# A change to a kernel

A Trainium2 kernel in Tile. Each change is traced through the code before it is run; then its result is given, and at the end why.

## The inputs

From the reference program:

~~~python
kernel_name = 'mk_adj_resnorm_d1_adj_512_9267eb'
def setup_inputs(seed: int = 0):
    np.random.seed(seed)
    _w = jnp.asarray
    def _rec_inputs():
        import jax
        import jax.numpy as jnp
        _gk = jax.random.key(seed)
        x = -0.0002928 + 1 * jax.random.normal(jax.random.fold_in(_gk, 1), (16, 1024, 512), jnp.float32)
        _w = (1.0 + jnp.arange(1024, dtype=jnp.float32)) ** -0.5
        _w = _w / _w.mean()
        _pij = jnp.clip(0.00390625 * _w[:, None] * _w[None, :], 0.0, 1.0)
        _a = jax.random.uniform(jax.random.fold_in(_gk, 2), (1024, 1024)) < _pij
        _af = _a.astype(jnp.float32)
        adj = _af
        return x, adj
    x, adj = _rec_inputs()
    def _L0_gnn_setup():
        import jax, jax.numpy as jnp
        import numpy as np
        B, N, D, H = (4, 2048, 512, 8)
        HD = D // H
        key = jax.random.key(seed)
        ks = jax.random.split(key, 10)
        x = jax.random.normal(ks[0], (B, N, D), dtype=jnp.float32)
        adj = (jax.random.uniform(ks[1], (N, N)) < 0.1).astype(jnp.float32)
        s = 1.0 / np.sqrt(D)
        Wq = jax.random.normal(ks[2], (D, D), dtype=jnp.float32) * s
        Wk = jax.random.normal(ks[3], (D, D), dtype=jnp.float32) * s
        Wv = jax.random.normal(ks[4], (D, D), dtype=jnp.float32) * s
        Wo = jax.random.normal(ks[5], (D, D), dtype=jnp.float32) * s
        bq = jnp.zeros((D,), jnp.float32)
        bk = jnp.zeros((D,), jnp.float32)
        bv = jnp.zeros((D,), jnp.float32)
        bo = jnp.zeros((D,), jnp.float32)
        return {'x': x, 'adj': adj, 'Wq': Wq, 'bq': bq, 'Wk': Wk, 'bk': bk, 'Wv': Wv, 'bv': bv, 'Wo': Wo, 'bo': bo}
    _L0_gnn_all = _L0_gnn_setup()
    _L0_gnn_in = {k: v for k, v in _L0_gnn_all.items() if k in ('Wq', 'bq', 'Wk', 'bk', 'Wv', 'bv', 'Wo', 'bo', )}
    del _L0_gnn_all
    return {
        "x": x,
        "adj": adj,
        "L0_gnn_Wq": _L0_gnn_in["Wq"],
        "L0_gnn_bq": _L0_gnn_in["bq"],
        "L0_gnn_Wk": _L0_gnn_in["Wk"],
        "L0_gnn_bk": _L0_gnn_in["bk"],
        "L0_gnn_Wv": _L0_gnn_in["Wv"],
        "L0_gnn_bv": _L0_gnn_in["bv"],
        "L0_gnn_Wo": _L0_gnn_in["Wo"],
        "L0_gnn_bo": _L0_gnn_in["bo"],
    }
~~~

## The kernel

This version passes the check below.

~~~python
from contextlib import ExitStack
import concourse.bass as bass
import concourse.tile as tile
from concourse import mybir
from concourse.bass import ds, ts
from concourse.masks import make_identity
from concourse._compat import with_exitstack
F32 = mybir.dt.float32
BF16 = mybir.dt.bfloat16
I32 = mybir.dt.int32
AF = mybir.ActivationFunctionType
OP = mybir.AluOpType
AX = mybir.AxisListType
HEADS = 8
EPS = 1e-5
NEG = 1e9
LIMIT = 28.0
OWN = (7, 3, 3, 1, 1, 2, 2, 2)
BLOCKS = (5, 2, 1, 2, 2, 1, 1, 1)
DEGREE = (80, 16, 16, 16, 16, 16, 16, 16)
AHEAD = 8
KG_BUFS, QG_BUFS, QT_BUFS, PV_BUFS = 8, 4, 3, 5
NO_ROW = 65536.0
LAZY = 2
ROWS = 3
EARLY = 10
LEAD_IN = 34
EDGES_FROM = (-33, -20, -16, -12, -8, -4, 1, 6)
PRODUCT = 0.86
SUM = 0.87
TRANSPOSE = 0.44
LEAD_SHARE = 3.45
P = 128
def tile_general(tc, ident, W, wk, wv, bias_qk, bo_bc, x, adj, out):
    nc = tc.nc
    B, N, D = x.shape
    HD = D // HEADS
    NPAIR = D // P
    NT = N // P
    HALF = N // 2
    scale = 1.0 / HD ** 0.5
    with tc.tile_pool(name="gwork", bufs=1) as work, tc.tile_pool(name="gsmall", bufs=2) as small, \
            tc.tile_pool(name="gpsum", bufs=1, space=bass.MemoryType.PSUM) as psum:
        W = dict(W)
        for name, w in (("k", wk), ("v", wv)):
            W[name] = work.tile([P, NPAIR, D], F32, name=f"g_w{name}")
            nc.sync.dma_start(W[name], w.rearrange("(c p) e -> p c e", p=P))
        neg_half = work.tile([P, 1], F32, name="g_neg_half")
        nc.gpsimd.memset(neg_half, -0.5)
        with tc.For_i(0, B, 1) as b:
            xs = work.tile([P, NT, D], F32, name="g_x")
            nc.sync.dma_start(xs, x[ds(b, 1), :, :].rearrange("o (t p) d -> p (o t) d", p=P))
            xT = work.tile([P, NPAIR, N], F32, name="g_xT")
            for c in range(NPAIR):
                p = psum.tile([P, 2, HALF], F32, tag="g_big", name=f"g_pxT_{c}", bufs=3)
                for t in range(NT):
                    nc.tensor.transpose(p[:, t // 4, ts(t % 4, P)], xs[:, t, ts(c, P)], ident)
                nc.vector.tensor_copy(xT[:, c, :], p.rearrange("p a n -> p (a n)"))
            v = work.tile([P, NT, D], F32, name="g_v")
            for t in range(NT):
                p = psum.tile([P, 2, HALF], F32, tag="g_big", name=f"g_pv_{t}", bufs=3)
                for c in range(NPAIR):
                    nc.tensor.matmul(p[:, 0, :], xT[:, c, ts(t, P)], W["v"][:, c, :], start=(c == 0), stop=(c == NPAIR - 1))
                nc.scalar.copy(v[:, t, :], p[:, 0, :])
            oT = work.tile([P, NPAIR, N], F32, name="g_oT")
            for hp in range(NPAIR):
                qk = []
                for i, name in enumerate("qk"):
                    p = psum.tile([P, 2, HALF], F32, tag="g_big", name=f"g_p{name}_{hp}", bufs=3)
                    for c in range(NPAIR):
                        for n in range(2):
                            nc.tensor.matmul(
                                p[:, n, :], W[name][:, c, ts(hp, P)], xT[:, c, ts(n, HALF)],
                                start=(c == 0), stop=(c == NPAIR - 1),
                            )
                    s = work.tile([P, N], F32, tag=f"g_{name}T", name=f"g_{name}T_{hp}")
                    k = i * NPAIR + hp
                    nc.vector.tensor_scalar(
                        s, p.rearrange("p a n -> p (a n)"), bias_qk[:, k:k + 1], scale if i == 0 else 1.0,
                        op0=OP.add, op1=OP.mult,
                    )
                    qk.append(s)
                q, k = qk
                for qt in range(NT):
                    m = work.tile([P, N], F32, tag="g_m", name=f"g_m_{hp}_{qt}", bufs=2)
                    nc.sync.dma_start(m, adj[ds(qt * P, P), :])
                    nc.gpsimd.tensor_scalar(m, m, -1.0, NEG, op0=OP.add, op1=OP.mult)
                    av = psum.tile([P, P], F32, tag="g_av", name=f"g_av_{hp}_{qt}")
                    for h in range(2):
                        sc = psum.tile([P, 2, HALF], F32, tag="g_big", name=f"g_sc_{hp}_{qt}_{h}", bufs=3)
                        for n in range(2):
                            nc.tensor.matmul(
                                sc[:, n, :], q[ts(h, HD), ts(qt, P)], k[ts(h, HD), ts(n, HALF)], start=True, stop=True
                            )
                        e = work.tile([P, N], F32, tag="g_e", name=f"g_e_{hp}_{qt}_{h}", bufs=2)
                        st = small.tile([P, 3], F32, name="g_st")
                        nc.vector.tensor_tensor_reduce(
                            out=e, in0=sc.rearrange("p a n -> p (a n)"), in1=m,
                            scale=-1.0, scalar=3.0e38, op0=OP.add, op1=OP.min, accum_out=st[:, 0:1],
                        )
                        nc.scalar.activation(e, e, AF.Exp, bias=st[:, 0:1], scale=-1.0, accum_out=st[:, 1:2])
                        nc.vector.reciprocal(st[:, 2:3], st[:, 1:2])
                        nc.vector.tensor_scalar(e, e, st[:, 2:3], None, op0=OP.mult)
                        pt = psum.tile([P, 2, HALF], F32, tag="g_big", name=f"g_pt_{hp}_{qt}_{h}", bufs=3)
                        for t in range(NT):
                            nc.tensor.transpose(pt[:, t // 4, ts(t % 4, P)], e[:, ts(t, P)], ident)
                        eT = work.tile([P, NT, P], F32, tag="g_eT", name=f"g_eT_{hp}_{qt}_{h}", bufs=2)
                        nc.scalar.copy(eT.rearrange("p t q -> p (t q)"), pt.rearrange("p a n -> p (a n)"))
                        for t in range(NT):
                            nc.tensor.matmul(
                                av[ts(h, HD), :], v[:, t, ds(hp * P + h * HD, HD)], eT[:, t, :],
                                start=(t == 0), stop=(t == NT - 1),
                            )
                    nc.vector.tensor_copy(oT[:, hp, ts(qt, P)], av)
            for t in range(NT):
                p = psum.tile([P, 2, HALF], F32, tag="g_big", name=f"g_po_{t}", bufs=3)
                for c in range(NPAIR):
                    nc.tensor.matmul(p[:, 0, :], oT[:, c, ts(t, P)], W["o"][:, c, :], start=(c == 0), stop=(c == NPAIR - 1))
                y = xs[:, t, :]
                nc.vector.tensor_tensor(y, p[:, 0, :], y, op=OP.add)
                nc.vector.tensor_tensor(y, y, bo_bc, op=OP.add)
                stats = small.tile([P, nc.vector.BN_STATS_DIM], F32, name="g_stats")
                mv = small.tile([P, nc.vector.BN_AGGR_DIM], F32, name="g_mv")
                nc.vector.bn_stats(stats, y)
                nc.vector.bn_aggr(mv, stats)
                rstd = small.tile([P, 1], F32, name="g_rstd")
                nc.vector.tensor_scalar(rstd, mv[:, 1:2], EPS, None, op0=OP.add)
                nc.gpsimd.tensor_tensor(rstd, rstd, neg_half, op=OP.pow)
                nc.vector.tensor_scalar(y, y, mv[:, 0:1], rstd, op0=OP.subtract, op1=OP.mult)
            nc.sync.dma_start(out[ds(b, 1), :, :].rearrange("o (t p) d -> p (o t) d", p=P), xs)
@with_exitstack
def kernel_body(
    ctx: ExitStack,
    tc: tile.TileContext,
    x: bass.AP,
    adj: bass.AP,
    wq: bass.AP,
    bq: bass.AP,
    wk: bass.AP,
    bk: bass.AP,
    wv: bass.AP,
    bv: bass.AP,
    wo: bass.AP,
    bo: bass.AP,
    out: bass.AP,
):
    nc = tc.nc
    B, N, D = x.shape
    HD = D // HEADS
    NPAIR = D // P
    NT = N // P
    HALF = N // 2
    HD2 = D // 2
    scale = 1.0 / HD ** 0.5
    assert N == 1024 and D == 512 and HD == 64 and max(BLOCKS) <= NT
    NS = sum(BLOCKS)
    NB = NS + sum(OWN)
    first = [sum(BLOCKS[:t]) for t in range(NT)]
    own = [sum(OWN[:t]) for t in range(NT)]
    const = ctx.enter_context(tc.tile_pool(name="const", bufs=1))
    ident = const.tile([P, P], F32, name="ident")
    make_identity(nc, ident)
    W = {}
    for name in "qo":
        W[name] = const.tile([P, NPAIR, D], F32, name=f"w{name}")
    bias_qk = const.tile([P, 2 * NPAIR], F32, name="bias_qk")
    bo_bc = const.tile([P, D], F32, name="bo_bc")
    flag = const.tile([1, 1], I32, name="flag")
    def broadcast(t, v):
        nc.scalar.dma_start(t, bass.AP(tensor=v.tensor, offset=v.offset, ap=[[0, P], [1, D]]))
    def load_w(t, w):
        nc.scalar.dma_start(t, w.rearrange("(c p) e -> p c e", p=P))
    with ExitStack() as main:
        one = main.enter_context(tc.tile_pool(name="one", bufs=1))
        work = main.enter_context(tc.tile_pool(name="work", bufs=1))
        small = main.enter_context(tc.tile_pool(name="small", bufs=4))
        psum = main.enter_context(tc.tile_pool(name="psum", bufs=1, space=bass.MemoryType.PSUM))
        dram = main.enter_context(tc.tile_pool(name="dram", bufs=1, space=bass.MemoryType.DRAM))
        def fill_psum(name):
            return psum.tile([P, HALF], F32, tag="fill", name=name, bufs=4)
        neg_half = one.tile([P, 1], F32, name="neg_half")
        nc.gpsimd.memset(neg_half, -0.5)
        neg_one = one.tile([P, 1], F32, name="neg_one")
        nc.gpsimd.memset(neg_one, -1.0)
        mean = one.tile([P, 1], F32, name="mean")
        nc.gpsimd.memset(mean, 1.0 / N)
        place = one.tile([P, N], F32, name="place")
        nc.gpsimd.iota(place, pattern=[[1, N]], base=1, channel_multiplier=0, allow_small_or_imprecise_dtypes=True)
        placed = one.tile([P, max(BLOCKS)], F32, name="placed")
        nc.gpsimd.iota(placed, pattern=[[P, max(BLOCKS)]], base=1, channel_multiplier=1, allow_small_or_imprecise_dtypes=True)
        query = one.tile([P, NT], F32, name="query")
        nc.gpsimd.iota(query, pattern=[[P, NT]], base=0, channel_multiplier=1, allow_small_or_imprecise_dtypes=True)
        before = one.tile([P, P], F32, name="before")
        bq_bc = one.tile([P, D], F32, name="bq_bc")
        bk_norm = one.tile([P, 1], F32, name="bk_norm")
        B11, B21, B22, T1, T2, T3, T4 = (
            one.tile([P, 2, D], F32, name=name) for name in ("b11", "b21", "b22", "t1", "t2", "t3", "t4")
        )
        B12 = [None]
        sums = one.tile([P, NS, P], F32, name="sums")
        key_row = one.tile([P, NB], I32, name="key_row")
        query_row = one.tile([P, NS], I32, name="query_row")
        absent = one.tile([P, NB - NS], F32, name="absent")
        check = one.tile([P, 2 * NT], F32, name="check")
        gmax = one.tile([P, 2 * B], F32, name="gmax")
        kv_rows = [dram.tile([N + 1, 2 * D], F32, name=f"kv_rows_{i}") for i in range(ROWS)]
        q_rows = [dram.tile([N, D], F32, name=f"q_rows_{i}") for i in range(ROWS)]
        zero = work.tile([1, D], F32, tag="q", name="zero", bufs=2)
        nc.gpsimd.memset(zero, 0.0)
        bias_rows = one.tile([2 * NPAIR, P], F32, name="bias_rows")
        bv_rows = one.tile([NPAIR, P], F32, name="bv_rows")
        def loads():
            load_w(W["q"], wq)
            broadcast(bq_bc, bq)
            nc.vector.tensor_scalar(bq_bc, bq_bc, scale, None, op0=OP.mult)
            yield
            B12[0] = work.tile([P, 2, D], F32, tag="kv", name="b12", bufs=5)
            load_w(B11, wk[0:HD2, :])
            load_w(B21, wk[HD2:D, :])
            load_w(B12[0], wv[0:HD2, :])
            load_w(B22, wv[HD2:D, :])
            for _ in range(3):
                yield
            load_w(W["o"], wo)
            for i in range(ROWS):
                nc.scalar.dma_start(kv_rows[i][N:N + 1, 0:D], zero)
            nc.vector.tensor_scalar(before, place[:, 0:P], -1.0, query[:, 0:1], op0=OP.add, op1=OP.is_gt)
            yield
            nc.vector.tensor_tensor(T1, B12[0], B11, op=OP.subtract)
            yield
            nc.vector.tensor_tensor(T2, B22, T1, op=OP.subtract)
            yield
            nc.vector.tensor_tensor(T3, B22, B12[0], op=OP.subtract)
            nc.vector.tensor_tensor(T4, B21, T2, op=OP.subtract)
            yield
            broadcast(bo_bc, bo)
            nc.scalar.dma_start(bias_rows[0:NPAIR, :], bq.rearrange("(c p) -> c p", p=P))
            nc.scalar.dma_start(bias_rows[NPAIR:, :], bk.rearrange("(c p) -> c p", p=P))
            nc.scalar.dma_start(bv_rows, bv.rearrange("(c p) -> c p", p=P))
        def bias_setup():
            bk_bc = work.tile([P, D], F32, tag="y", name="bk_bc", bufs=4)
            broadcast(bk_bc, bk)
            yield
            n8 = small.tile([P, HEADS], F32, name="bk_norms")
            nc.vector.tensor_tensor(bk_bc, bk_bc, bk_bc, op=OP.mult)
            nc.vector.tensor_reduce(n8, bk_bc.rearrange("p (h d) -> p h d", d=HD), axis=AX.X, op=OP.add)
            nc.vector.tensor_reduce(bk_norm, n8, axis=AX.X, op=OP.max)
            yield
            pb = fill_psum("pb")
            nc.tensor.transpose(pb[:, 0:2 * NPAIR], bias_rows, ident[:2 * NPAIR, :2 * NPAIR])
            nc.tensor.transpose(pb[:, 2 * NPAIR:3 * NPAIR], bv_rows, ident[:NPAIR, :NPAIR])
            yield
            nc.vector.tensor_copy(bias_qk, pb[:, 0:2 * NPAIR])
            bv_col = one.tile([P, NPAIR], F32, name="bv_col")
            nc.vector.tensor_copy(bv_col, pb[:, 2 * NPAIR:3 * NPAIR])
            bvb = work.tile([P, NPAIR, P], F32, tag="y", name="bvb", bufs=4)
            nc.vector.tensor_copy(bvb, bv_col[:, :, None].to_broadcast([P, NPAIR, P]))
            yield
            pb = fill_psum("pb3")
            for c in range(NPAIR):
                nc.tensor.matmul(pb, bvb[:, c, :], W["o"][:, c, :], start=(c == 0), stop=(c == NPAIR - 1))
            yield
            nc.vector.tensor_tensor(bo_bc, pb, bo_bc, op=OP.add)
        now, plan, rest, urgent = [0], {}, {}, []
        def later(k, fn):
            plan.setdefault(now[0] + k, []).append(fn)
        def later_last(k, fn):
            rest.setdefault(now[0] + k, []).append(fn)
        def edges(t):
            nb, J, K = BLOCKS[t], DEGREE[t], OWN[t]
            a = work.tile([P, N], F32, tag="kv", name=f"a_{t}", bufs=5)
            nc.sync.dma_start(a, adj[ds(t * P, P), :])
            for _ in range(3):
                yield
            v = work.tile([P, N], F32, tag="kv", name=f"codes_{t}", bufs=5)
            nc.gpsimd.tensor_tensor(v, a, place[:, 0:N], op=OP.mult)
            st = small.tile([P, 4], F32, name="est")
            deg, end, lim, off = (st[:, i:i + 1] for i in range(4))
            kl = small.tile([P, J + 2], F32, tag=f"kl{J}", name=f"kl_{t}", bufs=2)
            kr = small.tile([P, max(OWN)], F32, tag="kr", name=f"kr_{t}", bufs=2)
            yield
            nc.scalar.activation(a, a, AF.Copy, accum_out=deg)
            nc.scalar.activation(a, a, AF.Square, bias=neg_one, scale=2.0)
            nc.scalar.activation(a, a, AF.Square, bias=neg_one, accum_out=check[:, t:t + 1])
            yield
            for r in range(J // 8):
                nc.vector.max(out=kl[:, ts(r, 8)], in_=v)
                if r < J // 8 - 1:
                    nc.vector.scalar_tensor_tensor(
                        v, v, kl[:, r * 8 + 7:r * 8 + 8], v, op0=OP.is_lt, op1=OP.mult
                    )
                    yield
            nc.vector.tensor_scalar(off, kl[:, 0:1], 0.0, N + 1.0, op0=OP.is_le, op1=OP.mult)
            nc.vector.tensor_tensor(kl[:, 0:1], kl[:, 0:1], off, op=OP.add)
            rows, missing = kr[:, 0:K], absent[:, own[t]:own[t] + K]
            nc.vector.tensor_scalar(rows, kl[:, 0:K], -1.0, float(N), op0=OP.add, op1=OP.min)
            nc.vector.tensor_scalar(missing, rows, 0.0, None, op0=OP.is_lt)
            yield
            nc.vector.scalar_tensor_tensor(
                key_row[:, NS + own[t]:NS + own[t] + K], missing, NO_ROW, rows, op0=OP.mult, op1=OP.max
            )
            nc.vector.tensor_scalar(missing, missing, -NEG, None, op0=OP.mult)
            nc.vector.tensor_scalar(deg, deg, -float(K), 0.0, op0=OP.add, op1=OP.max)
            yield
            po = fill_psum(f"poff_{t}")
            nc.tensor.matmul(po[:, 0:1], before, deg, start=True, stop=True)
            yield
            nc.vector.tensor_copy(off, po[:, 0:1])
            nc.vector.tensor_scalar(kl[:, J:J + 1], po[:, 0:1], -float(K), None, op0=OP.add)
            nc.vector.tensor_copy(kl[:, J + 1:J + 2], query[:, t:t + 1])
            nc.vector.tensor_tensor(end, off, deg, op=OP.add)
            nc.vector.tensor_scalar(lim, end, -float(nb * P), 0.0, op0=OP.add, op1=OP.max)
            nc.vector.scalar_tensor_tensor(
                check[:, NT + t:NT + t + 1], deg, float(K - J), lim, op0=OP.add, op1=OP.max
            )
            of = work.tile([P, max(BLOCKS) * P], F32, tag="of", name=f"of_{t}", bufs=1)
            o, span = of[:, 0:nb * P], place[:, 0:nb * P]
            nc.vector.tensor_scalar(o, span, off, None, op0=OP.is_gt)
            nc.vector.scalar_tensor_tensor(o, span, end, o, op0=OP.is_le, op1=OP.mult)
            yield
            step = min(nb, HALF // (J + 2))
            assert step * J <= D
            for i0 in range(0, nb, step):
                n = min(step, nb - i0)
                g0 = first[t] + i0
                pg = fill_psum(f"pe_{t}_{i0}")
                g = pg[:, 0:n * (J + 2)].rearrange("p (n j) -> p n j", n=n)
                for i in range(n):
                    nc.tensor.matmul(g[:, i, :], of[:, ts(i0 + i, P)], kl, start=True, stop=True)
                yield
                e = small.tile([P, 2, n], F32, tag=f"ee{n}", name=f"ee_{t}_{i0}", bufs=2)
                m = work.tile([P, D], F32, tag="qk", name=f"em_{t}_{i0}", bufs=2)[:, 0:n * J].rearrange("p (n j) -> p n j", n=n)
                nc.vector.tensor_tensor(e[:, 0, :], placed[:, i0:i0 + n], g[:, :, J], op=OP.subtract)
                nc.vector.tensor_tensor(
                    m, place[:, None, 0:J].to_broadcast([P, n, J]), e[:, 0, :, None].to_broadcast([P, n, J]),
                    op=OP.is_equal,
                )
                nc.vector.tensor_tensor(m, g[:, :, 0:J], m, op=OP.mult)
                nc.vector.tensor_reduce(e[:, 1, :], m, axis=AX.X, op=OP.add)
                nc.vector.tensor_scalar(e[:, 1, :], e[:, 1, :], -1.0, None, op0=OP.add)
                nc.vector.tensor_scalar(e[:, 0, :], e[:, 1, :], 0.0, NO_ROW, op0=OP.is_lt, op1=OP.mult)
                nc.vector.tensor_tensor(key_row[:, g0:g0 + n], e[:, 1, :], e[:, 0, :], op=OP.max)
                nc.vector.tensor_copy(query_row[:, g0:g0 + n], g[:, :, J + 1])
            for i0 in range(0, nb, 4):
                n = min(4, nb - i0)
                pt = fill_psum(f"pof_{t}_{i0}")
                for i in range(n):
                    nc.tensor.transpose(pt[:, ts(i, P)], of[:, ts(i0 + i, P)], ident)
                yield
                nc.scalar.copy(
                    sums[:, first[t] + i0:first[t] + i0 + n, :], pt[:, 0:n * P].rearrange("p (n q) -> p n q", n=n)
                )
        X, XT, SX, KV, VSUM, NRM, Y, OT, PS = {}, {}, {}, {}, {}, {}, {}, {}, {}
        set_up = {}
        def load_x(b, t):
            if b < B:
                X[b, t] = work.tile([P, D], F32, tag="x", name=f"x_{b}_{t}", bufs=3)
                nc.sync.dma_start(X[b, t], x[b, ds(t * P, P), :])
        def transpose_x(b, t):
            def pe():
                xs = X.pop((b, t))
                p = fill_psum(f"pxT_{b}_{t}")
                for c in range(NPAIR):
                    nc.tensor.transpose(p[:, ts(c, P)], xs[:, ts(c, P)], ident)
                def out():
                    XT[b, t] = work.tile([P, D], F32, tag="xT", name=f"xT_{b}_{t}", bufs=4)
                    nc.scalar.copy(XT[b, t], p)
                    n = b * NT + t + 3
                    load_x(n // NT, n % NT)
                    if t % 2 and (b, t) != (0, 1):
                        later(1, combine)
                def combine():
                    s = [work.tile([P, HD2], F32, tag=f"s{i}", name=f"s{i}_{b}_{t}", bufs=1 + i // 4) for i in (1, 2, 3, 4)]
                    x0, x1 = XT[b, t - 1], XT[b, t]
                    nc.vector.tensor_tensor(s[0], x1[:, 0:HD2], x1[:, HD2:D], op=OP.add)
                    nc.vector.tensor_tensor(s[2], x0[:, 0:HD2], x1[:, 0:HD2], op=OP.subtract)
                    nc.vector.tensor_tensor(s[1], s[0], x0[:, 0:HD2], op=OP.subtract)
                    nc.vector.tensor_tensor(s[3], x0[:, HD2:D], s[1], op=OP.subtract)
                    SX[b, t // 2] = s
                later(1, out)
            return [(TRANSPOSE, pe, None)]
        def product(name, lhs, w, out):
            def unit(c):
                if c == 0:
                    PS[name] = fill_psum(name)
                p = PS[name]
                nc.tensor.matmul(p, lhs()[:, ts(c, P)], w[:, c, :], start=(c == 0), stop=(c == NPAIR - 1))
                if c == NPAIR - 1:
                    del PS[name]
                    later(1, lambda: out(p))
            return [(PRODUCT, lambda c=c: unit(c), None) for c in range(NPAIR)]
        def norm(b, t, i, s):
            if t == 0 and i == 0:
                NRM[b] = work.tile([P, 2, NT, HEADS], F32, tag="nrm", name=f"nrm_{b}", bufs=2)
            for h in range(HEADS):
                sq = work.tile([P, HD], F32, tag="sq", name=f"sq_{b}_{t}_{i}_{h}", bufs=2)
                nc.scalar.activation(sq, s[:, ts(h, HD)], AF.Square, accum_out=NRM[b][:, i, t, h:h + 1])
        def pair(b, j):
            tt = 2 * j, 2 * j + 1
            R = {}
            def new_kv(i):
                KV[b, tt[i]] = work.tile([P, 2 * D], F32, tag="kv", name=f"kv_{b}_{tt[i]}", bufs=5)
                return KV[b, tt[i]]
            def out_q(i, p):
                assert gathered[0] >= NB * (b - ROWS + 1)
                q = work.tile([P, D], F32, tag="q", name=f"q_{b}_{tt[i]}", bufs=2)
                nc.vector.scalar_tensor_tensor(q, p, scale, bq_bc, op0=OP.mult, op1=OP.add)
                nc.sync.dma_start(q_rows[b % ROWS][ds(tt[i] * P, P), :], q)
                later_last(1, lambda: norm(b, tt[i], 0, q))
            def out_k(i, p):
                kv = new_kv(i)
                nc.scalar.copy(kv[:, 0:D], p)
                later_last(1, lambda: norm(b, tt[i], 1, kv[:, 0:D]))
            def out_v(i, p):
                nc.scalar.copy(KV[b, tt[i]][:, D:], p)
                send(i)
            def send(i):
                kv = KV[b, tt[i]]
                nc.sync.dma_start(kv_rows[b % ROWS][ds(tt[i] * P, P), :], kv)
                R["sent"] = R.get("sent", 0) + 1
                if R["sent"] == 2:
                    later(1, add_v)
                    if j == NT // 2 - 1:
                        later(2, lambda: urgent.append(mean_pe))
            def add_v():
                kv = [KV.pop((b, t))[:, D:] for t in tt]
                if j == 0:
                    VSUM[b] = work.tile([P, D], F32, tag="vsum", name=f"vsum_{b}", bufs=1)
                    nc.vector.tensor_tensor(VSUM[b], kv[0], kv[1], op=OP.add)
                else:
                    for v in kv:
                        nc.vector.tensor_tensor(VSUM[b], VSUM[b], v, op=OP.add)
            def mean_pe():
                p = fill_psum(f"pm_{b}")
                nc.tensor.matmul(p[0:1, :], mean, VSUM.pop(b), start=True, stop=True)
                def out():
                    m = work.tile([1, D], F32, tag="q", name=f"mean_{b}", bufs=2)
                    nc.scalar.copy(m, p[0:1, :])
                    nc.sync.dma_start(kv_rows[b % ROWS][N:N + 1, D:], m)
                    set_up[b] = True
                    nrm = NRM.pop(b)
                    for i in range(2):
                        nc.vector.tensor_reduce(
                            gmax[:, i * B + b:i * B + b + 1], nrm[:, i, :, :], axis=AX.XY, op=OP.max
                        )
                later(1, out)
            def lhs(i):
                return lambda: XT[b, tt[i]]
            q0, q1 = (product(f"pq_{b}_{tt[i]}", lhs(i), W["q"], lambda p, i=i: out_q(i, p)) for i in range(2))
            n = b * NT + 2 * j + 2
            xt = [u for t in (n, n + 1) if t < B * NT for u in transpose_x(t // NT, t % NT)]
            if (b, j) == (0, 0):
                def plain(i, name, top, bottom, out):
                    def unit(c):
                        if c == 0:
                            PS[name] = fill_psum(name)
                        w = top() if c < 2 else bottom
                        nc.tensor.matmul(PS[name], XT[b, tt[i]][:, ts(c, P)], w[:, c % 2, :], start=(c == 0), stop=(c == 3))
                        if c == 3:
                            p = PS.pop(name)
                            later(1, lambda: out(i, p))
                    return [(PRODUCT, lambda c=c: unit(c), None) for c in range(NPAIR)]
                units = q0 + q1 + xt
                for i in range(2):
                    units += plain(i, f"pk_{i}", lambda: B11, B21, out_k)
                for i in range(2):
                    units += plain(i, f"pv_{i}", lambda: B12[0], B22, out_v)
                return units
            def a(i, h):
                return XT[b, tt[i]][:, ts(h, HD2)]
            def unit(bank, left, right, first, after, need):
                def pe():
                    if first:
                        R[bank] = fill_psum(f"p{bank}_{b}_{j}") if bank[0] == "p" else psum.tile(
                            [P, HALF], F32, tag=bank, name=f"{bank}_{b}_{j}", bufs=1
                        )
                    l = left()
                    for c in range(2):
                        nc.tensor.matmul(
                            R[bank], l[:, ts(c, P)], right[:, c, :], start=(first and c == 0), stop=(c == 1),
                            skip_group_check=True,
                        )
                    later(1, after)
                return [(2 * PRODUCT, pe, lambda: (need is None or need in R) and (b, j) in SX)]
            def temp(name):
                R[name] = work.tile([P, D], F32, tag=name, name=f"{name}_{b}_{j}", bufs=1)
                return R[name]
            def out_e():
                nc.scalar.copy(temp("e"), R["x"])
            def out_w():
                nc.vector.tensor_tensor(temp("w"), R["p6"], R["e"], op=OP.add)
            def out_g():
                nc.vector.tensor_tensor(temp("g"), R["p7"], R["w"], op=OP.add)
            def out_k1():
                kv = KV[b, tt[1]]
                nc.vector.tensor_tensor(kv[:, 0:D], R["p4"], R["g"], op=OP.add)
                send(1)
                later_last(1, lambda: norm(b, tt[1], 1, kv[:, 0:D]))
            def out_v1():
                nc.vector.tensor_tensor(new_kv(1)[:, D:], R["z"], R["g"], op=OP.add)
                R["v1"] = True
            def out_v0():
                nc.vector.tensor_tensor(KV[b, tt[0]][:, D:], R["z"], R["w"], op=OP.add)
                send(0)
            def s(i):
                return lambda: SX[b, j][i - 1]
            units = []
            units += unit("x", lambda: a(0, 0), B11, True, out_e, None)
            units += unit("p6", s(2), T2, True, out_w, None)
            units += q0
            units += unit("x", lambda: a(0, 1), B21, False, lambda: out_k(0, R["x"]), "e")
            units += unit("p7", s(3), T3, True, out_g, None)
            units += xt
            units += unit("z", s(1), T1, True, out_v1, None)
            units += q1
            units += unit("p4", lambda: a(1, 1), T4, True, out_k1, None)
            units += unit("z", s(4), B22, False, out_v0, "v1")
            return units
        loaded = {}
        def load_y(b, t):
            Y[b, t] = work.tile([P, D], F32, tag="y", name=f"y_{b}_{t}", bufs=4)
            loaded[b, t] = now[0]
            nc.sync.dma_start(Y[b, t], x[b, ds(t * P, P), :])
            later(2, lambda: nc.gpsimd.tensor_tensor(Y[b, t], Y[b, t], bo_bc, op=OP.add))
        def finish(b, t):
            def out(p):
                OT.pop((b, t))
                y = Y[b, t]
                st = small.tile([P, 5], F32, name="stats", bufs=6)
                nc.vector.scalar_tensor_tensor(y, p, 1.0, y, op0=OP.mult, op1=OP.add, accum_out=st[:, 0:1])
                def centre():
                    nc.vector.tensor_scalar(st[:, 1:2], st[:, 0:1], -1.0 / D, None, op0=OP.mult)
                def spread():
                    sq = work.tile([P, D], F32, tag="ysq", name=f"ysq_{b}_{t}", bufs=1)
                    nc.scalar.activation(sq, y, AF.Square, bias=st[:, 1:2], accum_out=st[:, 2:3])
                def root():
                    nc.gpsimd.tensor_scalar(st[:, 2:3], st[:, 2:3], 1.0 / D, EPS, op0=OP.mult, op1=OP.add)
                    nc.gpsimd.tensor_tensor(st[:, 3:4], st[:, 2:3], neg_half, op=OP.pow)
                    nc.gpsimd.tensor_tensor(st[:, 4:5], st[:, 3:4], st[:, 1:2], op=OP.mult)
                def norm_out():
                    nc.scalar.activation(y, y, AF.Identity, bias=st[:, 4:5], scale=st[:, 3:4])
                    nc.sync.dma_start(out_ap[b, ds(t * P, P), :], y)
                    del Y[b, t]
                later(1, centre)
                later_last(1, spread)
                later(2, root)
                later_last(4, norm_out)
            out_ap = out_dram
            return product(f"po_{b}_{t}", lambda: OT[b, t], W["o"], out)
        KG, QG, PV, PSUM, QT = {}, {}, {}, {}, {}
        blocks = [(b, t, i) for b in range(B) for t in range(NT) for i in range(OWN[t] + BLOCKS[t])]
        def gather(n):
            b, t, i = blocks[n]
            if i == 0:
                QT[b, t] = work.tile([P, D], F32, tag="qt", name=f"qt_{b}_{t}", bufs=QT_BUFS)
                nc.sync.dma_start(QT[b, t], q_rows[b % ROWS][ds(t * P, P), :])
            if i < OWN[t]:
                g = NS + own[t] + i
            else:
                g = first[t] + i - OWN[t]
                QG[n] = work.tile([P, D], F32, tag="qg", name=f"qg_{n}", bufs=QG_BUFS)
                nc.gpsimd.indirect_dma_start(
                    out=QG[n], out_offset=None, in_=q_rows[b % ROWS],
                    in_offset=bass.IndirectOffsetOnAxis(ap=query_row[:, g:g + 1], axis=0),
                )
            KG[n] = work.tile([P, 2 * D], F32, tag="kvg", name=f"kvg_{n}", bufs=KG_BUFS)
            nc.gpsimd.indirect_dma_start(
                out=KG[n], out_offset=None, in_=kv_rows[b % ROWS],
                in_offset=bass.IndirectOffsetOnAxis(ap=key_row[:, g:g + 1], axis=0),
                bounds_check=N, oob_is_err=False,
            )
        S = {}
        QK = {}
        def products(n):
            b, t, i = blocks[n]
            if i < OWN[t]:
                q = QT[b, t] if i < OWN[t] - 1 else QT.pop((b, t))
            else:
                q = QG.pop(n)
            QK[n] = work.tile([P, D], F32, tag="qk", name=f"qk_{n}", bufs=2)
            nc.vector.tensor_tensor(QK[n], q, KG[n][:, 0:D], op=OP.mult)
        def scores(n):
            S[n] = small.tile([P, HEADS], F32, tag="s", name=f"s_{n}", bufs=4)
            nc.vector.tensor_reduce(S[n], QK.pop(n).rearrange("p (h d) -> p h d", d=HD), axis=AX.X, op=OP.add)
        def exponentials(n):
            b, t, i = blocks[n]
            if i == 0:
                PV[n] = work.tile([P, D + HEADS], F32, tag="pv0", name=f"pv_{n}", bufs=2)
            else:
                PV[n] = work.tile([P, D + HEADS], F32, tag="pv", name=f"pv_{n}", bufs=PV_BUFS)
            bias = absent[:, own[t] + i:own[t] + i + 1] if i < OWN[t] else 0.0
            nc.scalar.activation(PV[n][:, D:], S.pop(n), AF.Exp, bias=bias)
        def by_act(n):
            b, t, i = blocks[n]
            return 0 < i < OWN[t] or ((b == B - 1 or i >= OWN[t]) and n % 2 == 0)
        def weigh(n):
            v, pv = KG.pop(n), PV[n]
            if by_act(n):
                for h in range(HEADS):
                    nc.scalar.activation(
                        pv[:, ts(h, HD)], v[:, ds(D + h * HD, HD)], AF.Copy, scale=pv[:, D + h:D + h + 1]
                    )
                return
            nc.vector.tensor_tensor(
                pv[:, 0:D].rearrange("p (h d) -> p h d", d=HD),
                v[:, D:].rearrange("p (h d) -> p h d", d=HD),
                pv[:, D:, None].to_broadcast([P, HEADS, HD]), op=OP.mult,
            )
        def add_own(n):
            b, t, i = blocks[n]
            pv = PV.pop(n)
            if i == 0:
                PV[b, t] = pv
            else:
                nc.vector.tensor_tensor(PV[b, t], PV[b, t], pv, op=OP.add)
        def add_up(n):
            b, t, i = blocks[n]
            i -= OWN[t]
            if i == 0:
                PSUM[b, t] = psum.tile([P, 2, HALF], F32, tag="sum", name=f"sum_{b}_{t}", bufs=1)
            m, pv = sums[:, first[t] + i, :], PV.pop(n)
            kw = dict(start=(i == 0), stop=(i == BLOCKS[t] - 1))
            nc.tensor.matmul(PSUM[b, t][:, 0, 0:HD2], m, pv[:, 0:HD2], **kw)
            nc.tensor.matmul(PSUM[b, t][:, 1, 0:HD2 + HEADS], m, pv[:, HD2:], **kw)
        def normalise(b, t):
            s, pv = PSUM.pop((b, t)), PV.pop((b, t))
            o = work.tile([P, D], F32, tag="o", name=f"o_{b}_{t}", bufs=2)
            r = small.tile([P, HEADS], F32, tag="rden", name=f"rden_{b}_{t}", bufs=2)
            nc.vector.tensor_tensor(r, s[:, 1, HD2:HD2 + HEADS], pv[:, D:], op=OP.add)
            nc.vector.tensor_tensor(
                o.rearrange("p (a d) -> p a d", a=2), s[:, :, 0:HD2], pv[:, 0:D].rearrange("p (a d) -> p a d", a=2),
                op=OP.add,
            )
            nc.vector.reciprocal(r, r)
            o8 = o.rearrange("p (h d) -> p h d", d=HD)
            nc.vector.tensor_tensor(o8, o8, r[:, :, None].to_broadcast([P, HEADS, HD]), op=OP.mult)
            def transpose():
                p = fill_psum(f"poT_{b}_{t}")
                for c in range(NPAIR):
                    nc.tensor.transpose(p[:, ts(c, P)], o[:, ts(c, P)], ident)
                def out():
                    OT[b, t] = work.tile([P, D], F32, tag="oT", name=f"oT_{b}_{t}", bufs=LAZY + 2)
                    nc.scalar.copy(OT[b, t], p)
                    later(1, lambda: done.append((b, t)))
                later(1, out)
            later(1, lambda: urgent.append(transpose))
        def guard():
            g = small.tile([P, 4], F32, name="g")
            for i in range(2):
                nc.vector.tensor_reduce(g[:, i:i + 1], gmax[:, ts(i, B)], axis=AX.X, op=OP.max)
            nc.vector.tensor_reduce(g[:, 2:3], check, axis=AX.X, op=OP.max)
            nc.vector.tensor_copy(g[:, 3:4], bk_norm)
            yield
            pg = fill_psum("pgt")
            nc.tensor.transpose(pg[0:4, 0:P], g, ident)
            yield
            m = small.tile([4, 1], F32, name="gm")
            nc.vector.tensor_reduce(m, pg[0:4, 0:P], axis=AX.X, op=OP.max)
            yield
            pg = fill_psum("pgt2")
            nc.tensor.transpose(pg[0:1, 0:4], m, ident[0:4, 0:4])
            yield
            r = small.tile([1, 8], F32, name="r")
            nc.vector.tensor_copy(r[:, 0:4], pg[0:1, 0:4])
            yield
            half = neg_half[0:1, 0:1]
            for i in (0, 1, 3):
                nc.gpsimd.tensor_scalar(r[:, i:i + 1], r[:, i:i + 1], 1e-30, None, op0=OP.max)
                nc.gpsimd.tensor_tensor(r[:, 4 + i:5 + i], r[:, i:i + 1], half, op=OP.pow)
                nc.gpsimd.tensor_tensor(r[:, i:i + 1], r[:, i:i + 1], r[:, 4 + i:5 + i], op=OP.mult)
            yield
            nc.vector.tensor_tensor(r[:, 4:5], r[:, 1:2], r[:, 3:4], op=OP.add)
            nc.vector.tensor_tensor(r[:, 4:5], r[:, 4:5], r[:, 0:1], op=OP.mult)
            nc.vector.tensor_scalar(r[:, 4:5], r[:, 4:5], LIMIT, None, op0=OP.is_le)
            nc.vector.tensor_scalar(r[:, 5:6], r[:, 2:3], 0.0, None, op0=OP.is_le)
            nc.vector.tensor_tensor(r[:, 6:7], r[:, 4:5], r[:, 5:6], op=OP.mult)
            nc.vector.tensor_scalar(flag, r[:, 6:7], -1.0, 1.0, op0=OP.mult, op1=OP.add)
        out_dram = out
        done, gathered = [], [0]
        for i in range(KG_BUFS):
            nc.gpsimd.memset(work.tile([P, 2 * D], F32, tag="kvg", name=f"kvg_first_{i}", bufs=KG_BUFS), 0.0)
        total = len(blocks)
        prep = {}
        for t in range(NT):
            prep.setdefault(EDGES_FROM[t], []).append(edges(t))
        prep.setdefault(12 - LEAD_IN, []).append(bias_setup())
        preps = [loads()]
        prep.setdefault((B - 1) * NB, []).append(guard())
        with tc.manual_schedule():
            fronts = transpose_x(0, 0) + transpose_x(0, 1)
            for b in range(B):
                for j in range(NT // 2):
                    fronts += pair(b, j)
            fronts_time = sum(u[0] for u in fronts)
            batch_time = fronts_time / B
            finishing, last_finish = [], -LEAD_IN
            credit = 0.0
            for t in range(3):
                load_x(0, t)
            n = -LEAD_IN
            while n < total or plan or rest or urgent or done or finishing:
                now[0] = n
                if n < 0:
                    share = LEAD_SHARE if n > -LEAD_IN else TRANSPOSE * 1.5
                elif n % NB == 0:
                    left = sum(u[0] for u in fronts)
                    goal = fronts_time - (n // NB + 2 + EARLY / NB) * batch_time
                    share = (max(0.0, left - goal) + NT * NPAIR * PRODUCT + NS * SUM) / NB
                if 0 <= n + 3 < total:
                    exponentials(n + 3)
                if 0 <= n + 4 < total:
                    products(n + 4)
                while gathered[0] < min(n + AHEAD + 1, total) and blocks[gathered[0]][0] in set_up:
                    gather(gathered[0])
                    gathered[0] += 1
                if 0 <= n + 1 < total and not by_act(n + 1):
                    weigh(n + 1)
                if 0 <= n < total and blocks[n][2] < OWN[blocks[n][1]]:
                    add_own(n)
                if 0 <= n + 4 < total:
                    scores(n + 4)
                if 1 <= n <= total and (n == total or blocks[n][2] == 0):
                    normalise(*blocks[n - 1][:2])
                for fn in plan.pop(n, ()):
                    fn()
                if 0 <= n + 2 < total and by_act(n + 2):
                    weigh(n + 2)
                for fn in rest.pop(n, ()):
                    fn()
                credit += share
                if 0 <= n < total and blocks[n][2] >= OWN[blocks[n][1]]:
                    add_up(n)
                    credit -= SUM
                for tile_done in done[:2 if not fronts else 1 if len(done) >= LAZY else 0]:
                    if tile_done not in Y:
                        load_y(*tile_done)
                first_unit = True
                while credit > 0 or urgent:
                    if urgent and not (first_unit and fronts):
                        urgent.pop(0)()
                        continue
                    if not finishing and len(done) > (LAZY if fronts else 0) and n > loaded.get(done[0], n) and n > last_finish + 1:
                        finishing = finish(*done.pop(0))
                        last_finish = n
                    units = finishing or fronts
                    if not units:
                        if urgent:
                            urgent.pop(0)()
                            continue
                        break
                    cost, fn, ready = units[0]
                    if ready and not ready():
                        if urgent:
                            urgent.pop(0)()
                            continue
                        break
                    del units[0]
                    fn()
                    credit -= cost
                    first_unit = False
                credit = min(credit, share)
                preps += prep.pop(n, [])
                preps = [g for g in preps if next(g, True) is None]
                n += 1
    word = nc.values_load(
        flag[0:1, 0:1], min_val=0, max_val=1, skip_runtime_bounds_check_because="the guard writes 0 or 1"
    )
    with tc.If(word > 0):
        tile_general(tc, ident, W, wk, wv, bias_qk, bo_bc, x, adj, out)
_INS = ['x', 'adj', 'L0_gnn_Wq', 'L0_gnn_bq', 'L0_gnn_Wk', 'L0_gnn_bk', 'L0_gnn_Wv', 'L0_gnn_bv', 'L0_gnn_Wo', 'L0_gnn_bo']
_OUTS = [((16, 1024, 512), 'float32')]
def kernel(**inputs):
    import numpy as _np
    import concourse.bacc as _bacc
    import concourse.tile as _tile
    from concourse import mybir as _mybir
    from concourse.bass_utils import run_bass_kernel_spmd as _run
    nc = _bacc.Bacc("TRN2", target_bir_lowering=False, num_devices=1)
    arrays, args = {}, []
    for name in _INS:
        a = _np.ascontiguousarray(inputs[name])
        arrays[f"in_{name}_dram"] = a
        args.append(nc.dram_tensor(f"in_{name}_dram", a.shape, _mybir.dt.from_np(a.dtype), kind="ExternalInput").ap())
    for i, (shape, dtype) in enumerate(_OUTS):
        dt = _mybir.dt.from_np(_np.dtype(dtype))
        args.append(nc.dram_tensor(f"out_{i}_dram", shape, dt, kind="ExternalOutput").ap())
    with _tile.TileContext(nc) as tc:
        kernel_body(tc, *args)
    r = _run(nc, [arrays], core_ids=[0])
    got = tuple(r.results[0][f"out_{i}_dram"] for i in range(len(_OUTS)))
    return got[0]
~~~

## The check

Each version is built for the chip and then run in the instruction-level simulator with its race detector on. The run must end, and the outputs must be finite and agree with the reference within bounds. A version can fail by a data race, a semaphore race, a deadlock, NaN or inf, wrong values, a read of memory that it has not written, or a refusal by the build. The simulator fills memory that was never written with NaN and refuses most reads of bytes that still belong to an earlier tile. Tile gives a tile its slot at its first write; tiles of one tag take their slots in the order in which the code first writes them, while other ready work may be reordered; a deadlock over slots is found when the kernel is built.

## Change 1, to the kernel above

~~~diff
--- before.py
+++ after.py
@@ -23,9 +23,9 @@
 NO_ROW = 65536.0
 LAZY = 2
 ROWS = 3
-EARLY = 10
+EARLY = 11
 LEAD_IN = 34
-EDGES_FROM = (-33, -20, -16, -12, -8, -4, 1, 6)
+EDGES_FROM = (-33, -30, -18, -14, -10, -5, 0, 5)
 PRODUCT = 0.86
 SUM = 0.87
 TRANSPOSE = 0.44
@@ -592,7 +592,7 @@
             nc.scalar.activation(PV[n][:, D:], S.pop(n), AF.Exp, bias=bias)
         def by_act(n):
             b, t, i = blocks[n]
-            return 0 < i < OWN[t] or ((b == B - 1 or i >= OWN[t]) and n % 2 == 0)
+            return 0 < i < OWN[t] or ((b in (0, B - 1) or i >= OWN[t]) and n % 2 == 0)
         def weigh(n):
             v, pv = KG.pop(n), PV[n]
             if by_act(n):
@@ -644,6 +644,8 @@
                     later(1, lambda: done.append((b, t)))
                 later(1, out)
             later(1, lambda: urgent.append(transpose))
+            if not fronts:
+                coming.append((b, t))
         def guard():
             g = small.tile([P, 4], F32, name="g")
             for i in range(2):
@@ -676,7 +678,7 @@
             nc.vector.tensor_tensor(r[:, 6:7], r[:, 4:5], r[:, 5:6], op=OP.mult)
             nc.vector.tensor_scalar(flag, r[:, 6:7], -1.0, 1.0, op0=OP.mult, op1=OP.add)
         out_dram = out
-        done, gathered = [], [0]
+        done, coming, gathered, fronts = [], [], [0], []
         for i in range(KG_BUFS):
             nc.gpsimd.memset(work.tile([P, 2 * D], F32, tag="kvg", name=f"kvg_first_{i}", bufs=KG_BUFS), 0.0)
         total = len(blocks)
@@ -687,7 +689,7 @@
         preps = [loads()]
         prep.setdefault((B - 1) * NB, []).append(guard())
         with tc.manual_schedule():
-            fronts = transpose_x(0, 0) + transpose_x(0, 1)
+            fronts += transpose_x(0, 0) + transpose_x(0, 1)
             for b in range(B):
                 for j in range(NT // 2):
                     fronts += pair(b, j)
@@ -731,9 +733,10 @@
                 if 0 <= n < total and blocks[n][2] >= OWN[blocks[n][1]]:
                     add_up(n)
                     credit -= SUM
-                for tile_done in done[:2 if not fronts else 1 if len(done) >= LAZY else 0]:
-                    if tile_done not in Y:
+                for tile_done in done[:0 if fronts and len(done) < LAZY else 1 if fronts else 2] + coming:
+                    if tile_done not in loaded and len(Y) < 4:
                         load_y(*tile_done)
+                coming[:] = [t for t in coming if t not in loaded]
                 first_unit = True
                 while credit > 0 or urgent:
                     if urgent and not (first_unit and fronts):
~~~

### Trace

1. The hunks in order:
   - `EARLY` 10→11 changes `goal` and `share`, so it moves the fronts.
   - `EDGES_FROM` moves the `edges(t)` start steps. It touches, among others, tags `kv`, `kl16`, `kr`, `of`, `fill` and `est`, plus `key_row`, `query_row` and `sums`.
   - `by_act` adds batch 0, touching `PV` and `KG` and moving work from DVE to ACT.
   - `normalise` appends to `coming` once `fronts` is empty.
   - `fronts` and `coming` are now created early, and `fronts +=` fills the list.
   - The load loop uses `loaded`, `len(Y) < 4` and `coming`, touching tag `y`, bufs=4.

2. Fronts in the lead-in. At n=-34 two transposes leave credit -0.22. Each later step adds 3.45.
   - -33 `pq_0`; -32 `pq_1`; -31 two `xt` and three units of `pk_0`; -30 `pk_0` ends; -29 `pk_1` ends; -28 `pv_0` ends; -27 `pv_1` ends, then `x` and `p6` of pair 1.
   - KV[0,0] is first written at -29 and KV[0,1] at -28. `add_v` frees both at -25.
   - B12 is last read at -27, by `T3` in `loads`.

3. Tag `kv`, bufs=5. Does starting edges(1) at -30 ask for a sixth slot?
   - edges(0): `a_0` -33..-29, `codes_0` -30..-19, because J=80 takes ten rounds.
   - edges(1): `a_1` -30..-26, `codes_1` -27..-24.
   - End of -30: b12, a_0, codes_0, a_1 = 4. At -29, +KV00 = 5, and a_0 is freed by the Squares. At -28, +KV01 = 5.
   - At -27 b12 ends before `codes_1`, because `loads` stands ahead in `preps` and the PE units run before `preps`. Count 5.
   - -25 leaves 2. KV02 comes at -24 and KV03 at -23, and both go at -20. Never six.

4. Later in `kv`: a_2 -18..-14, codes_2 -15..-12, KV04 and KV05 -18..-14, KV06 -13..-8, KV07 -11..-8, a_3 -14..-10, codes_3 -11..-8, a_4 from -10. The peak is 4. Around n=0..11 the edges hold at most two tiles (codes_5 -2..1, a_6 0..4, codes_6 3..6, a_7 5..9, codes_7 8..11) beside at most two KV tiles. It fits.

5. Tag `of`, bufs=1. With J=16 it is written at s+9 and last read at s+11.
   - edges(1): -21..-19. edges(0): -16..-13, since the r loop ends at -19. edges(2): -9..-7. edges(3): -5..-3. edges(4): -1..1. edges(5): 4..6. edges(6): 9..11. edges(7): 14..16.
   - edges(1) now overtakes edges(0), and the intervals stay disjoint.
   - `kl16`, bufs=2, is live s+5..s+10: kl_4 enters at -5 after kl_2 left at -8, kl_5 at 0 after kl_3 left at -4, kl_7 at 10 after kl_5 left at 5.
   - `kr` is used only at s+6..s+7, and for t=0 at -19..-18.

6. Tag `fill`, bufs=4.
   - -18: pof_1, two pxT and pq_5 = 4; pof_1 is then copied out before pb3.
   - -17: pq_5, p4, pb3, poff_0 = 4. -13: p7, two pxT, pof_0 = 4.
   - -7: p7, pm, two pxT while pe_2 is held = 5. Is that a cycle? The PE waits for DVE's reads of pe_2 in `preps` at -7. They need only matmuls issued at -8 and nothing later on the PE. pof_2 then waits for `out_g`, a DVE op on the finished p7. No cycle forms.
   - With the old start of -16, poff_2 was held at that same step, so the count there was five as well.

7. Are the edge results written in code before they are gathered? NB=36, and tile starts are 0,12,17,21,24,27,30,33.
   - Gathers start at -5, after `set_up[0]` at -6. Tile 0's own rows are written at -18 and its blocks at -14.
   - Tile 7: own rows at 12 against a gather at 25, blocks at 16 against 28, `sums` at 17 against 35.
   - `before` is written at -30, its first use is at -22, and `place` and `query` come earlier still. Each read follows its writer.

8. `EARLY`. At n=0 about 1.48 batches are done and `share` rises from about 2.88 to 2.94. Later a batch's fronts start near 36b-47.
   - `assert gathered[0] >= NB * (b - ROWS + 1)` needs 36b-72, and gathered is near 36b-38. It holds with wide room.
   - The other side is `products(36b)` at 36b-4, which needs the gather by 36b-5. The fronts now finish about a step earlier, so this margin grows.
   - Fronts end near n=530, and the guard at 540 reads `gmax` after the last norms.

9. `by_act` in batch 0. For even n with i=0, `exponentials(m)` is issued at m-3, `weigh(m)` on ACT at m-2, and `add_own(m)` at m. KG is popped once, one step earlier than on DVE, so eight `kvg` slots suffice.
   - `pv0`, bufs=2, with three-block tiles: the exp at n may wait for `normalise` at n. That waits for `add_up(n-1)`, whose ACT weighing was issued by n-3. No ACT instruction behind the exp is needed.
   - The operands are SBUF with a [P,1] scale, legal for ACT. Absent keys multiply finite memory by 0, since the slots were memset.

10. `fronts`: is the list seen by `normalise` the live one? `fronts +=` extends in place, and `del units[0]` works on the same object. Truth testing is right.

11. Loads of y. Could a tile be loaded twice, or never?
    - `loaded` is set in `load_y` and never cleared, so one load each, even if a tile is in both `done` and `coming`.
    - `finish` needs `n > loaded.get(done[0], n)`, so an unloaded head holds it back. Could four later tiles fill `Y` first? `done[:2]` comes ahead of `coming` each step, and a tile goes from `normalise` to `done` in three steps while tiles are at least three apart. So at most about one later tile precedes the head; the others in `Y` are being finished and leave at `norm_out`. Progress continues.
    - At most four y tiles are live, and `norm_out` issues the store before the delete, so a sync-queue load waits only on earlier stores.

12. Does `tensor_tensor(Y, Y, bo_bc)` still precede the residual sum? It is planned for load+2. `out` is planned at load+2 at the earliest and appended later, so code order holds and Tile adds the wait. `Y[b, t]` still exists then, since `norm_out` is four steps after `out`.
    - Does the limit hold back a load during the fronts and overfill `oT`, bufs=4? It bites only where a fifth y tile would have been asked for, with its load ahead of the freeing store on one sync queue. The passing schedule cannot contain that, and the tile rate is unchanged. A small shift from `EARLY` leaves some doubt here.

13. Weighing up: no fault was found. The riskiest new access is `a_1`/`codes_1` in tag `kv` beside b12 and codes_0, at exactly five slots. It is closed by the Squares on `a_0` at -29 and the last b12 read at -27 ahead of `codes_1`. What remains is a slot cycle in `fill` or `oT` from shifted steps. The forecast is a pass.

Verdict before the run: it passes the check (chance of passing: 87 in 100).

### Result

The version passed the check. It also gave the right result on a Trainium2 chip.

## Why change 1 passed

A near version deadlocked:

~~~text
DeadlockException: Deadlock detected!
Tile of_0_678 (needed by I-679, InstTensorScalarPtr from kernel.py::318) is waiting for a slot of tag 'of' of pool 'work' (bufs=1); all of that tag's slots are held by of_1_646.
If the tiles on a line above must be live at the same time, raise bufs= for their tag or give some of them another tag.
  line 790, in kernel: with _tile.TileContext(nc) as tc:
~~~

From that version to this one:

~~~diff
--- before.py
+++ after.py
@@ -24,7 +24,7 @@
 LAZY = 2
 ROWS = 3
-EARLY = 10
+EARLY = 11
 LEAD_IN = 34
-EDGES_FROM = (-33, -26, -22, -17, -12, -7, -2, 4)
+EDGES_FROM = (-33, -30, -18, -14, -10, -5, 0, 5)
 PRODUCT = 0.86
 SUM = 0.87
@@ -735,7 +735,7 @@
                     credit -= SUM
                 for tile_done in done[:0 if fronts and len(done) < LAZY else 1 if fronts else 2] + coming:
-                    if tile_done not in loaded:
+                    if tile_done not in loaded and len(Y) < 4:
                         load_y(*tile_done)
-                coming.clear()
+                coming[:] = [t for t in coming if t not in loaded]
                 first_unit = True
                 while credit > 0 or urgent:
~~~

The tightest place is tag `of`, bufs=1. `edges(t)` writes `of` at step s+9 and last reads it in the transposes at s+11 when J=16. For t=0, with J=80 and five blocks, the ten rounds and the second group of transposes make this -16..-13.

`EDGES_FROM` decides the order. With edges(1) at -30, `of_1` lives from -21 to -19, so its last reader stands in the code before `of_0` is first written at -16. The later starts give -9..-7, -5..-3, -1..1, 4..6, 9..11 and 14..16, all disjoint.

The near version started edges(1) at -26. There `of_1` lived from -17 to -15, and `of_0` was first written at -16, before the remaining matmuls and transposes that read `of_1`. The message names exactly this: `of_0_678` waits while `of_1_646` holds the only slot.

The deciding rule comes from the message and the stated slot rule: a tile takes its slot at its first write, and with one slot no reader of the old tile may stand behind work that needs the new one. In the near version, the transposes that read `of_1` at -15 write the `fill` tile `pof_1_0`. That tile comes after `pe_0_0`, which is written by matmuls that read `of_0`, so neither side can proceed. In the kernel before the change, edges(1) at -20 put `of_1` at -11..-9, after `of_0`.

Tag `kv` is also exactly full, at five, from -29 to -26. The Squares on `a_0` at -29 and `T3` at -27 keep it legal.

The trace in hindsight. Step 5 decided it: it recounted `of` under the new starts and saw edges(1) overtake edges(0) without overlap.

False steps:
- Step 4: "KV04 and KV05 -18..-14". KV05 is first written at -17.
- Step 7: "blocks at 16 against 28". Block 35 is gathered at n=27.
- Step 8: "about 1.48 batches" and "2.88 to 2.94". The lead-in spends about 114.5 against 79.3 per batch, about 1.44 batches, and the share at n=0 goes from about 2.96 to about 3.02.

The margins of step 7 stay wide. Step 12's "The passing schedule cannot contain that" was inferred without running the schedule. The pass settles its `oT` doubt and the `fill` doubt for this version.

To carry over. When start steps of interleaved generators move, list for each tag with bufs=1 the first-write and last-read step of every tile, including the one whose longer loop delays it, and require that the intervals stay disjoint in code order, whichever tile comes first, or, where they overlap, that no reader of the old tile stands behind work that needs the new one.
